# First-stage layer-norm pipeline: a deeper input ring, larger norm batches, and new schedules for statistics and norm steps

A Trainium2 kernel in raw Bass, reviewed for correctness before it was run.

## The reference

~~~python
import numpy as np
import jax
import jax.numpy as jnp
def _softmax(x, axis=-1):
    return jax.nn.softmax(x, axis=axis)
def _gelu(x):
    return jax.nn.gelu(x, approximate=True)
def _silu(x):
    return jax.nn.silu(x)
def _sigmoid(x):
    return jax.nn.sigmoid(x)
def _layernorm(x, axis=-1, eps=1e-05):
    m = jnp.mean(x, axis=axis, keepdims=True)
    v = jnp.var(x, axis=axis, keepdims=True)
    return (x - m) / jnp.sqrt(v + eps)
def _scatter_add(tgt, idx, src, axis=0):
    return tgt.at[idx].add(src)
def _segment_sum(src, seg, n):
    return jax.ops.segment_sum(src, seg, n)
kernel_name = 'mk_gnn_preln_d1_gnn_r64_c80b62'
def setup_inputs(seed: int=0):
    np.random.seed(seed)
    _w = jnp.asarray
    def _rec_inputs():
        import jax
        import jax.numpy as jnp
        _gk = jax.random.key(seed)
        x = -0.0008691 + 1 * jax.random.normal(jax.random.fold_in(_gk, 1), (50000, 128), jnp.float32)
        src = jax.random.randint(jax.random.fold_in(_gk, 2), (12500,), 0, 50000, jnp.int32)
        dst = jax.random.randint(jax.random.fold_in(_gk, 3), (12500,), 0, 50000, jnp.int32)
        _o = jnp.argsort(dst, stable=True)
        src = src[_o]
        dst = dst[_o]
        edge_attr_3 = 0.000463381 + 0.999898 * jax.random.normal(jax.random.fold_in(_gk, 12), (12500, 3), jnp.float32)
        edge_attr_32 = jax.random.uniform(jax.random.fold_in(_gk, 13), (12500, 32), jnp.float32, 0.0, 1)
        edge_attr_5 = 0.000898722 + 1.00012 * jax.random.normal(jax.random.fold_in(_gk, 14), (12500, 5), jnp.float32)
        return (x, src, dst, edge_attr_3, edge_attr_32, edge_attr_5)
    x, src, dst, edge_attr_3, edge_attr_32, edge_attr_5 = _rec_inputs()
    def _L0_gnn_setup():
        import jax, jax.numpy as jnp
        import numpy as np
        N_ATOMS, N_PAIRS, F_DIM, N_RBF = (10000, 4000, 128, 32)
        N_MLPS = 5
        def _silu(x):
            return x * jax.nn.sigmoid(x)
        def _resmlp(x, w1, b1, w2, b2, wout):
            h = x + jnp.dot(_silu(jnp.dot(_silu(x), w1) + b1), w2) + b2
            return jnp.dot(_silu(h), wout)
        key = jax.random.key(seed)
        ks = jax.random.split(key, 16)
        f_scale = F_DIM ** (-0.5)
        r_scale = N_RBF ** (-0.5)
        return {'x': jax.random.normal(ks[0], (N_ATOMS, F_DIM), dtype=jnp.float32), 'rbf': jax.random.uniform(ks[1], (N_PAIRS, N_RBF), dtype=jnp.float32), 'pij': jax.random.normal(ks[2], (N_PAIRS, 3), dtype=jnp.float32), 'dij': jax.random.normal(ks[3], (N_PAIRS, 5), dtype=jnp.float32), 'w_rs': jax.random.normal(ks[4], (N_RBF, F_DIM), dtype=jnp.float32) * r_scale, 'w_rp': jax.random.normal(ks[5], (N_RBF, F_DIM), dtype=jnp.float32) * r_scale, 'w_rd': jax.random.normal(ks[6], (N_RBF, F_DIM), dtype=jnp.float32) * r_scale, 'w_pp': jax.random.normal(ks[7], (F_DIM, 2 * F_DIM), dtype=jnp.float32) * f_scale, 'w_pd': jax.random.normal(ks[8], (F_DIM, 2 * F_DIM), dtype=jnp.float32) * f_scale, 'res_w1': jax.random.normal(ks[9], (N_MLPS, F_DIM, F_DIM), dtype=jnp.float32) * f_scale, 'res_b1': jnp.zeros((N_MLPS, F_DIM), dtype=jnp.float32), 'res_w2': jax.random.normal(ks[10], (N_MLPS, F_DIM, F_DIM), dtype=jnp.float32) * f_scale, 'res_b2': jnp.zeros((N_MLPS, F_DIM), dtype=jnp.float32), 'res_wout': jax.random.normal(ks[11], (N_MLPS, F_DIM, F_DIM), dtype=jnp.float32) * f_scale, 'idx_i': jnp.sort(jax.random.randint(ks[12], (N_PAIRS,), 0, N_ATOMS, dtype=jnp.int32)), 'idx_j': jax.random.randint(ks[13], (N_PAIRS,), 0, N_ATOMS, dtype=jnp.int32)}
    _L0_gnn_all = _L0_gnn_setup()
    _L0_gnn_in = {k: v for k, v in _L0_gnn_all.items() if k in ('w_rs', 'w_rp', 'w_rd', 'w_pp', 'w_pd', 'res_w1', 'res_b1', 'res_w2', 'res_b2', 'res_wout')}
    del _L0_gnn_all
    return {'x': x, 'src': src, 'dst': dst, 'edge_attr_3': edge_attr_3, 'edge_attr_32': edge_attr_32, 'edge_attr_5': edge_attr_5, 'L0_gnn_w_rs': _L0_gnn_in['w_rs'], 'L0_gnn_w_rp': _L0_gnn_in['w_rp'], 'L0_gnn_w_rd': _L0_gnn_in['w_rd'], 'L0_gnn_w_pp': _L0_gnn_in['w_pp'], 'L0_gnn_w_pd': _L0_gnn_in['w_pd'], 'L0_gnn_res_w1': _L0_gnn_in['res_w1'], 'L0_gnn_res_b1': _L0_gnn_in['res_b1'], 'L0_gnn_res_w2': _L0_gnn_in['res_w2'], 'L0_gnn_res_b2': _L0_gnn_in['res_b2'], 'L0_gnn_res_wout': _L0_gnn_in['res_wout']}
def reference(x, src, dst, edge_attr_3, edge_attr_32, edge_attr_5, L0_gnn_w_rs, L0_gnn_w_rp, L0_gnn_w_rd, L0_gnn_w_pp, L0_gnn_w_pd, L0_gnn_res_w1, L0_gnn_res_b1, L0_gnn_res_w2, L0_gnn_res_b2, L0_gnn_res_wout):
    import jax
    import jax.numpy as jnp
    def _L0_gnn_ref(x, rbf, pij, dij, w_rs, w_rp, w_rd, w_pp, w_pd, res_w1, res_b1, res_w2, res_b2, res_wout, idx_i, idx_j):
        import jax, jax.numpy as jnp
        import numpy as np
        N_ATOMS, N_PAIRS, F_DIM, N_RBF = (10000, 4000, 128, 32)
        N_MLPS = 5
        def _silu(x):
            return x * jax.nn.sigmoid(x)
        def _resmlp(x, w1, b1, w2, b2, wout):
            h = x + jnp.dot(_silu(jnp.dot(_silu(x), w1) + b1), w2) + b2
            return jnp.dot(_silu(h), wout)
        n = x.shape[0]
        gs = jnp.dot(rbf, w_rs)
        gp = jnp.dot(rbf, w_rp)[:, None, :] * pij[:, :, None]
        gd = jnp.dot(rbf, w_rd)[:, None, :] * dij[:, :, None]
        xx = _resmlp(x, res_w1[0], res_b1[0], res_w2[0], res_b2[0], res_wout[0])
        xs = _resmlp(x, res_w1[1], res_b1[1], res_w2[1], res_b2[1], res_wout[1])[idx_j]
        xp = _resmlp(x, res_w1[2], res_b1[2], res_w2[2], res_b2[2], res_wout[2])[idx_j]
        xd = _resmlp(x, res_w1[3], res_b1[3], res_w2[3], res_b2[3], res_wout[3])[idx_j]
        s = xx + jax.ops.segment_sum(gs * xs, idx_i, num_segments=n)
        p = jax.ops.segment_sum(gp * xp[:, None, :], idx_i, num_segments=n)
        d = jax.ops.segment_sum(gd * xd[:, None, :], idx_i, num_segments=n)
        pa, pb = jnp.split(jnp.dot(p, w_pp), 2, axis=-1)
        da, db = jnp.split(jnp.dot(d, w_pd), 2, axis=-1)
        y = s + (pa * pb).sum(-2) + (da * db).sum(-2)
        return _resmlp(y, res_w1[4], res_b1[4], res_w2[4], res_b2[4], res_wout[4])
    h = jnp.maximum(_layernorm(x, axis=-1), 0.0)
    x = x + _L0_gnn_ref(h, edge_attr_32, edge_attr_3, edge_attr_5, L0_gnn_w_rs, L0_gnn_w_rp, L0_gnn_w_rd, L0_gnn_w_pp, L0_gnn_w_pd, L0_gnn_res_w1, L0_gnn_res_b1, L0_gnn_res_w2, L0_gnn_res_b2, L0_gnn_res_wout, src, dst)
    return x
_drawn_inputs = setup_inputs
def setup_inputs(seed=0):
    import zlib
    import numpy as np
    out = dict(_drawn_inputs(seed))
    spreads = {'L0_gnn_res_b1': (0.0, 0.1), 'L0_gnn_res_b2': (0.0, 0.1)}
    factors = {}
    for name, (base, spread) in spreads.items():
        noise = np.random.default_rng([zlib.crc32(name.encode()), seed]).standard_normal(out[name].shape)
        drawn = base * np.exp(spread * noise) if base else spread * noise
        out[name] = jnp.asarray(drawn.astype(out[name].dtype))
    for name, factor in factors.items():
        out[name] = (out[name] * factor).astype(out[name].dtype)
    return out
~~~

## The kernel before

This version passed the check below.

Parts that the change does not touch are left out, as marked.

~~~python
import concourse.bass as bass
from concourse import mybir
from contextlib import ExitStack
class Step:
    def __init__(self, i, c, unroll, total):
        if isinstance(i, int):
            i, c = 0, i * unroll + c
        self.i, self.c, self.unroll, self.total = i, c, unroll, total
        self.peeled = isinstance(i, int)
    def live(self, lag=0):
        return not self.peeled or 0 <= self.c - lag < self.total
    def has(self, lag):
        return not self.peeled or self.c - lag >= 0
    def n(self, lag=0):
        return self.i * self.unroll + (self.c - lag)
    def slot(self, lag=0):
        return (self.c - lag) % self.unroll
    def uses(self, lag=0):
        return self.i + (self.c - lag) // self.unroll + 1
def alone(eng, passed):
    eng.sem_inc(passed, 1)
def run_steps(eng, body, unroll, total, first, last_lag, ahead):
    begin = -(-first // unroll)
    end = (total - ahead) // unroll
    for c in range(begin * unroll):
        body(Step(0, c, unroll, total))
    with eng.Fori(begin, end) as i:
        for c in range(unroll):
            body(Step(i, c, unroll, total))
    for c in range(end * unroll, total + last_lag):
        body(Step(0, c, unroll, total))
def load_group(eng, by_src, er, rb, nxt, s, k, TB, T, done):
    P, W = er.shape[0], by_src.shape[1]
    C = W - rb.shape[3]
    start, n = k * TB * P, min(TB, T - k * TB)
    rows = by_src[start:start + n * P, :].rearrange("(t p) w -> p t w", p=P)
    eng.dma_start(er[:, s, 0:n, 0:C], rows[:, :, 0:C]).then_inc(done, 16)
    eng.dma_start(rb[:, s, 0:n, :], rows[:, :, C:W]).then_inc(done, 16)
    eng.dma_start(nxt[:, s, 0:n], by_src[start + 1:start + n * P + 1, 0:1].rearrange("(t p) w -> p (t w)", p=P),
                  allow_slow_non_contiguous=True).then_inc(done, 16)
def gather_tile(pool, x, xg, er, s, j, done):
    pool.indirect_dma_start(
        out=xg[:, s, j, :], out_offset=None, in_=x,
        in_offset=bass.IndirectOffsetOnAxis(ap=er[:, s, j, 1:2].bitcast(mybir.dt.int32), axis=0)).then_inc(done, 16)
def gnn_kernel(nc, x, src, dst, attr3, attr32, attr5, w_rs, w_rp, w_rd, w_pp, w_pd,
               w1, b1, w2, b2, wout, out):
    fp32, i32, bf16 = mybir.dt.float32, mybir.dt.int32, mybir.dt.bfloat16
    ALU = mybir.AluOpType
    ACT = mybir.ActivationFunctionType
    AX = mybir.AxisListType
    P = 128
    N, F = x.shape
    E = src.shape[0]
    NRBF, NP3, ND5, NMLP = attr32.shape[1], attr3.shape[1], attr5.shape[1], w1.shape[0]
    EPS = 1e-5
    TB = 4
    BLOCK = TB * P
    NB = -(-N // BLOCK)
    NX = 14
    CH = 7
    OH = 49
    T = -(-E // P)
    CHUNKS = T // CH
    assert CHUNKS * CH == T
    FULL_P = E // T
    assert T <= 256 and T % OH == 0
    REST = E - FULL_P * T
    G = -(-T // TB)
    C_P = 2
    C_D = C_P + NP3
    C_RBF = C_D + ND5
    W = C_RBF + NRBF
    Q = P // TB
    assert NRBF == Q and C_RBF <= Q
    SRC_ROWS = T * P + 1
    SIDES = 2
    SPARE = 1 + TB + SIDES
    PAD = N
    LOW = 256
    xb_view = lambda row, dram: dram[row, :].rearrange("(p t) f -> p t f", t=TB)
    ctx = ExitStack()
    with ctx:
        def sb(name, shape, dt=fp32):
            return ctx.enter_context(nc.sbuf_tensor(name, shape, dt))
        def sem(name):
            return ctx.enter_context(nc.semaphore(name))
        by_low = nc.dram_tensor("edges_by_low", [P * T, W], fp32, kind="Internal").ap()
        by_src = nc.dram_tensor("edges_by_src", [SRC_ROWS, W], fp32, kind="Internal").ap()
        htab = nc.dram_tensor("node_h", [N, F], fp32, kind="Internal").ap()
        ysum = nc.dram_tensor("node_sums", [N + SPARE * P, F], fp32, kind="Internal").ap()
# ... lines 91 to 114 left out
        quad = ctx.enter_context(nc.psum_tensor("quad", [P, TB, 512], fp32))
        psum = [quad[:, j, :] for j in range(TB)] + [ctx.enter_context(nc.psum_tensor(f"bank{i}", [P, 512], fp32))[:, :] for i in range(TB, 8)]
        xin = sb("xin", [P, NX, TB, F])
        yin = sb("yin", [P, 4, TB, F])
        xn = sb("xn", [P, 4, TB, F])
        s1 = sb("s1", [P, 4, BLOCK])
        s2 = sb("s2", [P, 4, BLOCK])
        s3 = sb("s3", [P, 4, BLOCK])
        rowout = sb("rowout", [P, 4, TB, F])
        U = 4
        er = sb("er", [P, U, TB, Q])
        rb = sb("rb", [P, U, TB, NRBF])
        nxt = sb("nxt", [P, U, TB])
        rows_in = [sem(f"edge_rows_in{i}") for i in range(U)]
        gathered = [sem(f"gathered{i}") for i in range(U)]
        own = ctx.enter_context(ExitStack())
        def psb(name, shape, dt=fp32):
            return own.enter_context(nc.sbuf_tensor(name, shape, dt))
        pay = psb("pay", [P, T, W])
        st_src = psb("st_src", [P, T], i32)
        st_dst = psb("st_dst", [P, T], i32)
        st3 = psb("st3", [P, T, NP3])
        st5 = psb("st5", [P, T, ND5])
        st32 = psb("st32", [P, T, NRBF])
        digit_i = psb("digit_i", [P, T], i32)
        digit_f = psb("digit_f", [P, T])
        onehot = psb("onehot", [P, T, LOW], bf16)
        counts_h = psb("counts_h", [P, LOW], bf16)
        total = psb("total", [P, LOW])
        upto = psb("upto", [P, LOW])
        base = psb("base", [P, LOW])
        picked = psb("picked", [P, CH, LOW], bf16)
        rank_f = psb("rank_f", [P, T])
        rank_i = psb("rank_i", [P, T], i32)
        equal = psb("equal", [P, CHUNKS, CH, CH])
        earlier = psb("earlier", [P, CH, CH])
        corr = psb("corr", [P, T])
        warm = psb("warm", [P, 1])
        stat = psb("stat", [P, 16, TB, 6])
        lnt = psb("lnt", [P, 2, 6, 4 * TB])
        means = psb("means", [P, 2, 4 * TB])
        rnorm = psb("rnorm", [P, 2, 4 * TB])
        nbias = psb("nbias", [P, 2, 4 * TB])
        padrow = psb("padrow", [P, 3, W])
        groups = []
        at = P * T
        left = max(SRC_ROWS - at, 0)
        while left:
            each = 3 if left >= 3 else 1
            parts = min(P, left // each)
            groups.append((at, parts, each))
            at += parts * each
            left -= parts * each
        def load_parts(dram, tile, eng, s, per):
            n = 0
            cut = FULL_P // 16 * 16
            flat = dram.rearrange("e c -> (e c)") if len(dram.shape) == 2 else dram
            for lo, hi, size in ((0, cut, T), (cut, FULL_P, T), (FULL_P, FULL_P + 1, REST)):
                if hi > lo and size:
                    first = lo * T * per
                    eng.dma_start(tile[lo:hi, 0:size * per],
                                  flat[first:first + (hi - lo) * size * per].rearrange("(p c) -> p c", p=hi - lo)).then_inc(s, 16)
                    n += 1
            return n
        N_SRC = 3
        N_REST = 12
        class Pass:
            def __init__(self, n, onehots, bases, chunks, scatters, dram):
                self.n, self.onehots, self.bases, self.chunks, self.scatters, self.dram = n, onehots, bases, chunks, scatters, dram
            def made(self, k):
                g = k - self.onehots
                return range(OH * g, OH * (g + 1)) if 0 <= g < T // OH else range(0)
            def chunk(self, k, lag=0):
                for c in range(CHUNKS):
                    if self.chunks + 5 * c // 2 + lag == k:
                        return c
                return None
        def first_stage():
            m = 0
            BANK_X = (psum[0], psum[1], psum[2], psum[6])
            BANK_A, BANK_COUNT, BANK_RUN, BANK_O = psum[3], psum[4], psum[5], psum[7]
            passes = (Pass(0, 0, 2, 4, 5, by_low), Pass(1, 49, 51, 53, 54, by_src))
            LN_OPS = 20
            batches = [(0, 2), (2, 2)] + [(b, min(4, NB - b)) for b in range(4, NB, 4)]
            x_in = [sem(f"n_x_in{i}") for i in range(NX)]
            stored = [sem(f"n_stored{i}") for i in range(4)]
            h_stored = [sem(f"h_stored{i}") for i in range(4)]
            st_done, ln_done, xc_done, nrm_v, nrm_a = (sem("n_" + s) for s in (
                "stats_done", "norm_steps_done", "centred", "rectified_by_vector", "rectified_by_scalar"))
            xT_done, s1_done, a_done, s2_done, b_done, s3_done, o_done, row_done = (sem("n_" + s) for s in (
                "xT_done", "s1_done", "a_done", "s2_done", "b_done", "s3_done", "o_done", "row_done"))
            s_w, s_w2, s_cst, s_staged, s_src, s_edges, s_pay, s_init, s_back, s_dve = (sem(s) for s in (
                "weights_in", "edge_weights_in", "constants_made", "stages_cleared", "src_in", "edges_in",
                "payload_made", "tables_initialised", "sorted_by_low_in", "constants_derived"))
            s_dig, s_corr, s_oh, s_count, s_counts, s_total, s_base, s_run, s_pick, s_rank = (sem(s) for s in (
                "digits_made", "corrections_made", "onehots_made", "counts_done", "counts_read", "totals_done",
                "bases_made", "running_counts", "ranks_picked", "rank_indices_made"))
            s_scat = [sem(f"scattered{i}") for i in range(CH)]
            s_digit, s_key = sem("digit_steps"), sem("keys_as_integers")
            s_scan = sem("scan_steps")
            def at(b):
                return slice(N - BLOCK, N) if b == NB - 1 else slice(b * BLOCK, (b + 1) * BLOCK)
            def batch_of(b):
                return next(i for i, (s, n) in enumerate(batches) if s <= b < s + n)
            def stats_at(k):
                early = ((2, 3), (4, 5, 6, 7), (8, 9), (10, 11), (12, 13), (14,), (15,))
                blocks = early[k] if k < len(early) else (k + 9,)
                return [b for b in blocks if b < NB]
            def norm_steps_at(k):
                for B, (b, n) in enumerate(batches):
                    first, steps = ((0, 1), (0, 1), (1, 1), (3, 3))[B] if B < 4 else (b - 5, 4)
                    if B and first <= k < first + steps:
                        each = -(-LN_OPS // steps)
                        return [(B, i) for i in range(1, LN_OPS + 1) if (i - 1) // each == k - first]
                return []
            def by_scalar(b):
                k = max(b - 1, 0)
                return TB if any(ps.onehots <= k <= ps.onehots + T // OH for ps in passes) else TB // 2
            def by_vector(n):
                return sum(by_scalar(b) < TB for b in range(n))
            def picks_at(k):
                for ps in passes:
                    for half in (0, 1):
                        c = ps.chunk(k, half)
                        if c is not None:
                            return ps, c, half
                return None
            def sync(sp):
                def load_x(b):
                    s = b % NX
                    if b >= NX:
                        if by_vector(b - NX + 1):
                            sp.wait_ge(nrm_v, by_vector(b - NX + 1))
                        sp.wait_ge(nrm_a, b - NX + 1)
                    sp.dma_start(xin[:, s, :, :], xb_view(at(b), x)).then_inc(x_in[s], 16)
                def store(b):
                    s = b % 4
                    sp.wait_ge(row_done, b + 1)
                    if b == NB - 1:
                        sp.wait_ge(stored[(b - 1) % 4], 16 * ((b - 1) // 4 + 1))
                    sp.dma_start(xb_view(at(b), ysum), rowout[:, s, :, :]).then_inc(stored[s], 16)
                def store_h(b):
# ... lines 257 to 262 left out
                    sp.dma_start(xb_view(at(b), htab), xn[:, s, :, :]).then_inc(h_stored[s], 16)
                load_x(0)
                load_x(1)
                sp.wait_ge(s_staged, 1)
                assert load_parts(src, st_src[:, :], sp, s_src, 1) == N_SRC
                sp.dma_start(w1_sb[:, m, :], w1[m, :, :]).then_inc(s_w, 16)
                with nc.allow_non_contiguous_dma(reason="biases to partitions"):
                    sp.dma_start(b1_sb[:, :], b1.rearrange("m k -> k m"), allow_slow_non_contiguous=True).then_inc(s_w, 16)
                    sp.dma_start(b2_sb[:, :], b2.rearrange("m k -> k m"), allow_slow_non_contiguous=True).then_inc(s_w, 16)
                load_x(2)
                load_x(3)
                sp.dma_start(w2_sb[:, m, :], w2[m, :, :]).then_inc(s_w, 16)
                sp.dma_start(wo_sb[:, m, :], wout[m, :, :]).then_inc(s_w, 16)
                for b in range(4, 8):
                    load_x(b)
                sp.wait_ge(s_staged, 2)
                n_rest = 0
                for dram, tile, per in ((dst, st_dst, 1), (attr3, st3, NP3), (attr5, st5, ND5), (attr32, st32, NRBF)):
                    flat = tile[:, :] if per == 1 else tile[:, :, :].rearrange("p t c -> p (t c)")
                    n_rest += load_parts(dram, flat, sp, s_edges, per)
                assert n_rest == N_REST
                for b in range(8, NX):
                    load_x(b)
                store_h(0)
                store_h(1)
                for k in range(2, NB + 4):
                    if k < NB:
                        store_h(k)
                    if k == 6:
                        sp.wait_ge(s_cst, 4)
                        sp.dma_start(w1_sb[:, m + 1:, :], w1[m + 1:, :, :].rearrange("m k n -> k m n")).then_inc(s_w2, 16)
                        sp.dma_start(w2_sb[:, m + 1:, :], w2[m + 1:, :, :].rearrange("m k n -> k m n")).then_inc(s_w2, 16)
                        sp.dma_start(wo_sb[:, m + 1:, :], wout[m + 1:, :, :].rearrange("m k n -> k m n")).then_inc(s_w2, 16)
                        sp.dma_start(wpp_sb[:, :], w_pp).then_inc(s_w2, 16)
                        sp.dma_start(wpd_sb[:, :], w_pd).then_inc(s_w2, 16)
                        for j in range(TB):
                            for n, w in enumerate((w_rp, w_rd, w_rs)):
                                sp.dma_start(wr_sb[j * Q:j * Q + NRBF, n, :], w).then_inc(s_w2, 16)
                    if k == 10:
                        for row, parts, each in groups:
                            sp.dma_start(by_src[row:row + parts * each, :].rearrange("(p t) w -> p t w", t=each),
                                         padrow[0:parts, 0:each, :]).then_inc(s_init, 16)
                        for lo in range(0, SPARE, TB):
                            n = min(TB, SPARE - lo)
                            sp.dma_start(ysum[N + lo * P:N + (lo + n) * P, :].rearrange("(t p) f -> p t f", p=P),
                                         zeros[:, 0:n * F].rearrange("p (t f) -> p t f", t=n)).then_inc(s_init, 16)
                    if 0 <= k - 4 < NB:
                        store(k - 4)
                    if NX <= k + 12 < NB:
                        load_x(k + 12)
                for s in s_scat:
                    sp.wait_ge(s, 2 * 16 * CHUNKS)
                sp.wait_ge(s_init, 16 * (-(-SPARE // TB) + len(groups)))
                with nc.allow_non_contiguous_dma(reason="one word of each row"):
                    for g in (0, 1):
                        load_group(sp, by_src, er, rb, nxt, g, g, TB, T, rows_in[g])
            def gpsimd(pool):
                def keep_pace(ps, t):
                    half = 2 * ps.scatters + 5 * t // 6
                    if half % 2 == 0:
                        pool.wait_ge(xT_done, min(half // 2, NB))
                    else:
                        pool.wait_ge(b_done, min(half // 2 - 2, NB))
                def scatter(ps, c):
                    pool.wait_ge(s_rank, ps.n * CHUNKS + c + 1)
                    for j in range(CH):
                        t = c * CH + j
                        keep_pace(ps, t)
                        nc.gpsimd.indirect_dma_start(
                            out=ps.dram, out_offset=bass.IndirectOffsetOnAxis(ap=rank_i[:, t:t + 1], axis=0),
                            in_=pay[:, t, :], in_offset=None).then_inc(s_scat[j], 16)
                nc.gpsimd.iota(column[:, :], [[1, LOW]], base=0, channel_multiplier=0,
                               allow_small_or_imprecise_dtypes=True)
                nc.gpsimd.iota(part[:, :], [[0, 1]], base=0, channel_multiplier=1,
                               allow_small_or_imprecise_dtypes=True)
                nc.gpsimd.memset(zeros[:, :], 0.0).then_inc(s_cst, 1)
                nc.gpsimd.memset(st_src[:, :], PAD).then_inc(s_staged, 1)
                nc.gpsimd.memset(st_dst[:, :], 0)
                nc.gpsimd.memset(st3[:, :, :], 0.0)
                nc.gpsimd.memset(st5[:, :, :], 0.0)
                nc.gpsimd.memset(st32[:, :, :], 0.0).then_inc(s_staged, 1)
# ... lines 344 to 350 left out
                pool.wait_ge(s_cst, 3)
                nc.gpsimd.memset(padrow[:, :, 0:1], float(PAD)).then_inc(s_cst, 1)
                pool.wait_ge(s_edges, 16 * N_REST)
                nc.gpsimd.tensor_copy(pay[:, :, 0:1], st_src[:, :].unsqueeze(2))
                nc.gpsimd.tensor_copy(pay[:, :, 1:2].bitcast(i32), st_dst[:, :].unsqueeze(2))
                nc.gpsimd.tensor_copy(pay[:, :, C_P:C_D], st3[:, :, :])
                nc.gpsimd.tensor_copy(pay[:, :, C_D:C_RBF], st5[:, :, :])
                nc.gpsimd.tensor_copy(pay[:, :, C_RBF:W], st32[:, :, :]).then_inc(s_pay, 1)
                pool.wait_ge(s_pay, 1)
                for c in range(CHUNKS):
                    scatter(passes[0], c)
                for s in s_scat:
                    pool.wait_ge(s, 16 * CHUNKS)
                nc.gpsimd.dma_start(pay[:, :, :], by_low.rearrange("(p t) w -> p t w", t=T)).then_inc(s_back, 16)
                pool.wait_ge(s_back, 16)
                pool.wait_ge(s_init, 16 * (-(-SPARE // TB) + len(groups)))
                for c in range(CHUNKS):
                    scatter(passes[1], c)
                for s in s_scat:
                    pool.wait_ge(s, 2 * 16 * CHUNKS)
                for b in range(NB - 4, NB):
                    pool.wait_ge(h_stored[b % 4], 16 * (b // 4 + 1))
                pool.wait_ge(rows_in[0], 48)
                for j in range(TB):
                    gather_tile(nc.gpsimd, htab, yin, er, 0, j, gathered[0])
            def vector(dve):
                def stats(b, lo, hi):
                    s = b % NX
                    if lo == 0:
                        dve.wait_ge(x_in[s], 16 * (b // NX + 1))
                    for j in range(lo, hi):
                        last = nc.vector.bn_stats(stat[:, b % 16, j, :], xin[:, s, j, :])
                    if hi == TB:
                        last.then_inc(st_done, 1)
                def norm_step(B, i):
                    b, n = batches[B]
                    q, w, at0 = B % 2, n * TB, B * LN_OPS
                    st = stat[:, b % 16:b % 16 + n, :, :].rearrange("p b t c -> p (b t) c")
                    t = [lnt[:, q, i, 0:w] for i in range(6)]
                    mean, r, nb = means[:, q, 0:w], rnorm[:, q, 0:w], nbias[:, q, 0:w]
                    V_ = nc.vector
                    needs = {4: 1, 5: 2, 6: 4, 7: 6, 8: 6, 9: 7, 10: 9}.get(i, i - 1 if i > 10 else 0)
                    if needs:
                        dve.wait_ge(ln_done, at0 + needs)
                    if i == 1:
                        dve.wait_ge(st_done, b + n)
                        V_.tensor_tensor(t[1], st[:, :, 1], st[:, :, 4], ALU.subtract).then_inc(ln_done, 1)
                    elif i == 2:
                        V_.tensor_tensor(t[0], st[:, :, 1], st[:, :, 4], ALU.add).then_inc(ln_done, 1)
                    elif i == 3:
                        V_.tensor_tensor(t[2], st[:, :, 2], st[:, :, 5], ALU.add).then_inc(ln_done, 1)
                    elif i == 4:
                        V_.tensor_tensor(t[1], t[1], t[1], ALU.mult).then_inc(ln_done, 1)
                    elif i == 5:
                        V_.tensor_scalar(mean, t[0], 0.5, None, ALU.mult).then_inc(ln_done, 1)
                    elif i == 6:
                        V_.scalar_tensor_tensor(out=t[1], in0=t[1], scalar=F / 4.0, in1=t[2], op0=ALU.mult, op1=ALU.add).then_inc(ln_done, 1)
                    elif i == 7:
                        V_.tensor_scalar(t[2], t[1], 1.0 / F, EPS, ALU.mult, ALU.add).then_inc(ln_done, 1)
                    elif i == 8:
                        V_.tensor_scalar(t[3], t[1], -0.5 / F, -0.5 * EPS, ALU.mult, ALU.add).then_inc(ln_done, 1)
                    elif i == 9:
                        V_.tensor_single_scalar(t[4].bitcast(i32), t[2].bitcast(i32), 1, op=ALU.arith_shift_right).then_inc(ln_done, 1)
                    elif i == 10:
                        V_.tensor_scalar(t[5].bitcast(i32), t[4].bitcast(i32), -1.0, float(0x5f3759df), ALU.mult, ALU.add).then_inc(ln_done, 1)
                    elif i in (11, 14, 17):
                        V_.tensor_tensor(t[0], t[5], t[5], ALU.mult).then_inc(ln_done, 1)
                    elif i in (12, 15, 18):
                        V_.tensor_tensor(t[0], t[0], t[3], ALU.mult).then_inc(ln_done, 1)
                    elif i in (13, 16):
                        V_.scalar_tensor_tensor(out=t[5], in0=t[0], scalar=1.5, in1=t[5], op0=ALU.add, op1=ALU.mult).then_inc(ln_done, 1)
                    elif i == 19:
                        if B >= 2:
                            last = batches[B - 2][0] + batches[B - 2][1]
                            dve.wait_ge(nrm_a, last)
                            if by_vector(last):
# ... lines 427 to 430 left out
                def centre(b):
                    if b < NB and by_scalar(b) < TB:
                        B = batch_of(b)
                        q, i, s, d = B % 2, (b - batches[B][0]) * TB, b % NX, TB - by_scalar(b)
                        dve.wait_ge(ln_done, (B + 1) * LN_OPS)
                        if b >= 4:
                            dve.wait_ge(xT_done, b - 3)
                            dve.wait_ge(h_stored[b % 4], 16 * (b // 4))
                        nc.vector.tensor_tensor(xn[:, b % 4, 0:d, :], xin[:, s, 0:d, :],
                                                means[:, q, i:i + d].unsqueeze(2).to_broadcast([P, d, F]), ALU.subtract).then_inc(xc_done, 1)
                def rectify(b):
                    if b < NB and by_scalar(b) < TB:
                        B = batch_of(b)
                        q, i, d = B % 2, (b - batches[B][0]) * TB, TB - by_scalar(b)
                        dve.wait_ge(xc_done, by_vector(b + 1))
                        nc.vector.scalar_tensor_tensor(out=xn[:, b % 4, 0:d, :], in0=xn[:, b % 4, 0:d, :], scalar=0.0,
                                                       in1=rnorm[:, q, i:i + d].unsqueeze(2).to_broadcast([P, d, F]),
                                                       op0=ALU.max, op1=ALU.mult).then_inc(nrm_v, 1)
                def digits(ps):
                    n = ps.n
                    if n == 0:
                        dve.wait_ge(s_src, 16 * N_SRC)
                        nc.vector.tensor_single_scalar(digit_i[:, :], st_src[:, :], LOW - 1, op=ALU.bitwise_and).then_inc(s_digit, 1)
                    else:
                        dve.wait_ge(s_back, 16)
                        nc.vector.tensor_copy(digit_i[:, :], pay[:, :, 0]).then_inc(s_key, 1)
# ... lines 457 to 479 left out
                def totals(ps):
                    dve.wait_ge(s_total, ps.n + 1)
                    nc.vector.tensor_copy(total[:, :], BANK_COUNT[:, 0:LOW]).then_inc(s_scan, 1)
                    dve.wait_ge(s_scan, 2 * ps.n + 1)
                    nc.vector.tensor_tensor_scan(upto[:, :], total[:, :], zeros[:, 0:LOW], 0.0, ALU.add, ALU.add).then_inc(s_scan, 1)
                    dve.wait_ge(s_scan, 2 * ps.n + 2)
                    nc.vector.tensor_tensor(base[:, :], upto[:, :], total[:, :], ALU.subtract).then_inc(s_base, 1)
                def picks(ps, c, half, between):
                    n = ps.n
# ... lines 489 to 518 left out
                for k in range(NB):
                    blocks, todo, pick = stats_at(k), norm_steps_at(k), picks_at(k)
                    def next_norm_step():
                        if todo:
                            norm_step(*todo.pop(0))
                    centre(k + 1)
                    for b in blocks:
                        for j in range(TB):
                            stats(b, j, j + 1)
                            if k >= 7:
                                next_norm_step()
                        if b == blocks[0]:
                            rectify(k + 1)
                    if not blocks:
                        rectify(k + 1)
                    if pick:
                        picks(*pick, next_norm_step)
                    for ps in passes:
                        if k == ps.onehots and ps.n:
                            digits(ps)
                        if len(ps.made(k)):
                            onehots(ps, k, next_norm_step)
                        if k == ps.onehots + T // OH:
# ... lines 542 to 573 left out
            def scalar(act):
                def norm(b, j):
                    if b < NB and TB - by_scalar(b) <= j < TB:
                        B = batch_of(b)
                        q, i, s = B % 2, (b - batches[B][0]) * TB + j, b % NX
                        act.wait_ge(ln_done, (B + 1) * LN_OPS)
                        if b >= 4:
                            act.wait_ge(xT_done, b - 3)
                            if j == TB - by_scalar(b):
                                act.wait_ge(h_stored[b % 4], 16 * (b // 4))
                        ins = nc.scalar.activation(xn[:, b % 4, j, :], xin[:, s, j, :], ACT.Relu,
                                                   bias=nbias[:, q, i:i + 1], scale=rnorm[:, q, i:i + 1])
                        if j == TB - 1:
                            ins.then_inc(nrm_a, 1)
# ... lines 588 to 699 left out
        def final_stage(edges_added):
            m = NMLP - 1
            LAG = 4
            AHEAD = 4
            BANK_X = (psum[0], psum[1], psum[2], psum[6])
            BANK_A, BANK_O = psum[3], psum[7]
# ... lines 706 to 712 left out
            passed = fsem("waits_passed")
            def steps(eng, body):
                run_steps(eng, body, 4, NB, LAG + 4, LAG, AHEAD)
            def sync(sp):
                def load_x(k, lag):
                    if k.live(lag):
                        s = k.slot(lag)
                        if k.has(lag + 4):
                            sp.wait_ge(row_done, k.n(lag + 3))
                            alone(sp, passed)
                        sp.dma_start(xin[:, s, :, :], xb_view(rows_of(k)(lag), x)).then_inc(x_in[s], 16)
                def load_y(k, lag):
                    if k.live(lag):
# ... lines 726 to 730 left out
                def body(k):
                    if k.peeled and k.c == 0:
                        load_x(k, 0)
                        edges_added(sp)
                        load_y(k, 0)
                        load_y(k, -1)
                    load_y(k, -2)
                    if not k.peeled or k.c:
                        load_x(k, 0)
                steps(sp, body)
                wait_stored(sp, stored)
            def vector(dve):
                def body(k):
                    if k.live(3):
# ... lines 745 to 749 left out
                        nc.vector.tensor_tensor(rowout[:, q, :, :].rearrange("p t f -> p (t f)"), BANK_O[:, :],
                                                xin[:, q, :, :].rearrange("p t f -> p (t f)"), ALU.add).then_inc(row_done, 1)
                steps(dve, body)
            def scalar(act):
                def silu1(k):
# ... lines 755 to 783 left out
                def body(k):
# ... lines 785 to 787 left out
                    store(k)
                steps(act, body)
            def tensor(pe):
                def body(k):
# ... lines 792 to 811 left out
                    if k.live(3):
# ... lines 813 to 819 left out
                        last.then_inc(o_done, 1)
                steps(pe, body)
            return sync, None, vector, scalar, tensor
        node_stored, node_made, node_drained, node = first_stage()
# ... lines 824 to 847 left out
def edge_phase(nc, env):
    fp32, i32 = mybir.dt.float32, mybir.dt.int32
    ALU = mybir.AluOpType
    ACT = mybir.ActivationFunctionType
    AX = mybir.AxisListType
    P, F, TB, G, T, W, Q, NRBF, BLOCK = (env[n] for n in ("P", "F", "TB", "G", "T", "W", "Q", "NRBF", "BLOCK"))
# ... lines 854 to 862 left out
    MLP = (2, 3, 1)
    NC = NP3 + ND5
    SIDES = env["SIDES"]
    def tiles(k):
        return min(TB, T - k * TB)
    hT = sb("hT", [P, 2, BLOCK])
    h2 = sb("h2", [P, 3, BLOCK])
# ... lines 870 to 875 left out
    AB = sb("AB", [P, TB, 4, F])
# ... lines 877 to 889 left out
    NT = T
# ... lines 891 to 901 left out
    bsum = nc.dram_tensor("border_sums_by_tile", [G * TB, Q // SIDES, SIDES, 4 * F], fp32, kind="Internal").ap()
    ssum = nc.dram_tensor("border_s_sums_by_tile", [G * TB, Q, F], fp32, kind="Internal").ap()
    BANK_A, BANK_B, BANK_O, BANK_AB = psum[4:8]
    BANK_HT, BANK_T = psum[3], (psum[0], psum[1])
    EARLY = 20
    NE = EARLY * TB
    ITEM_STEPS = 2 + NC.bit_length() - 1
# ... lines 909 to 923 left out
    def sync(sp):
# ... lines 925 to 938 left out
        def load_items(lo, hi, done):
            for side in range(SIDES):
# ... lines 941 to 943 left out
                sp.dma_start(items_s[lo:hi, side, :], ssum[lo:hi, side, :]).then_inc(done, 16)
        with nc.allow_non_contiguous_dma(reason="first and last key of each tile"):
            for n, at in enumerate((0, P - 1, P)):
                sp.dma_start(keys[0:NT, n:n + 1], by_src[at:at + (NT - 1) * P + 1:P, 0:1],
# ... lines 948 to 989 left out
    def vector(dve):
# ... lines 991 to 1006 left out
        def message(k, m):
            if k < G:
                dve.wait_ge(o_done, 3 * k + m + 1)
                dve.wait_ge(gate_done, k + 1)
                if k >= 2:
                    if m < 2:
                        dve.wait_ge(ab_ps, TB * (k - 1))
                    else:
                        dve.wait_ge(bd_ps, k - 1)
                        dve.wait_ge(sum_done, k - 1)
                e = tiles(k) * P
                dest = mT[:, k % 2, m, :] if m < 2 else msg[:, k % 2, :, :].rearrange("p t f -> p (t f)")
                nc.vector.tensor_tensor(dest[:, 0:e], BANK_O[:, 0:e], gate[:, m, 0:e], ALU.mult).then_inc(msg_done, 1)
        def masks(t):
# ... lines 1021 to 1102 left out
        def joined_segments():
            prods = item_prod[0:NT, 0, :, :]
            for c in range(NC // 2):
                dve.wait_ge(item_c, c + 1)
                pair = psum[c].rearrange("p (c h f) -> p c h f", c=2, h=2)
                step(nc.vector.tensor_tensor(prods[:, 2 * c:2 * c + 2, :], item_half[0:NT, 0:2, :] if c % 2 == 0 else item_half[0:NT, 2:4, :],
                                             pair[0:NT, :, 1, :], ALU.mult))
                if c:
# ... lines 1111 to 1229 left out
    def tensor(pe):
# ... lines 1231 to 1247 left out
        def up(k, m):
            if k < G:
                pe.wait_ge(s1_done, k + 1)
                if m == 0:
                    pe.wait_ge(eT_done, k + 1)
                else:
                    pe.wait_ge(s2_done, 3 * k + m)
                e = tiles(k) * P
# ... lines 1256 to 1265 left out
        def gates(k):
            if k < G:
# ... lines 1268 to 1272 left out
                for m in range(3):
                    for j in range(tiles(k)):
                        rows = slice(j * Q, j * Q + NRBF)
                        out = quad[:, j, m * P:(m + 1) * P]
                        if m < 2:
                            last = nc.tensor.matmul(out, wr_sb[rows, m, :], eR[rows, q, :], start=m == 0, stop=True, skip_group_check=True)
                        else:
                            last = nc.tensor.matmul(out, eR[rows, q, :], wr_sb[rows, m, :], start=False, stop=True, skip_group_check=True)
                last.then_inc(g_ps, 1)
        def outp(k, m):
            if k < G:
# ... lines 1284 to 1290 left out
                if m < 2:
                    e = tiles(k) * P
                    last = nc.tensor.matmul(BANK_O[:, 0:e], wo_sb[:, MLP[m], :], s3[:, m, 0:e], start=True, stop=True)
                else:
                    for j in range(tiles(k)):
                        last = nc.tensor.matmul(BANK_O[:, j * P:(j + 1) * P], s3[:, m, j * P:(j + 1) * P], wo_sb[:, MLP[m], :], start=True, stop=True)
                last.then_inc(o_done, 1)
        def seg(t):
            if 0 <= t < G:
                q = t % 2
                if t + 1 < G:
                    pe.wait_ge(gate_done, t + 2)
                else:
                    pe.wait_ge(prod_done, TB * t)
                for j in range(tiles(t)):
# ... lines 1306 to 1347 left out
        def sums(t):
            if 0 <= t < G:
                pe.wait_ge(sum_done, t + 1)
                if t + 2 < G + 1:
                    pe.wait_ge(msg_done, min(3 * (t + 2), 3 * G))
                for j in range(tiles(t)):
                    last = nc.tensor.matmul(BANK_O[:, j * P:(j + 1) * P], same[:, j, :], allsum[:, 1, j, :], start=True, stop=True)
# ... lines 1355 to 1416 left out
    def edges_added(eng):
        for j in range(TB):
            eng.wait_ge(added[j], 16 * (G if j < tiles(G - 1) else G - 1))
        eng.wait_ge(item_added, 16 * SIDES)
    return edges_added, (sync, gpsimd, vector, scalar, tensor)
_PRE = "L0_gnn_"
_INS = ["x", "src", "dst", "edge_attr_3", "edge_attr_32", "edge_attr_5"] + [
    _PRE + n for n in ("w_rs", "w_rp", "w_rd", "w_pp", "w_pd", "res_w1", "res_b1", "res_w2", "res_b2", "res_wout")]
def kernel(**inputs):
# ... lines 1426 to 1431 left out
    for name in _INS:
        a = _np.ascontiguousarray(inputs[name])
        arrays[f"in_{name}_dram"] = a
        args.append(nc.dram_tensor(f"in_{name}_dram", a.shape, _mybir.dt.from_np(a.dtype), kind="ExternalInput").ap())
    out = nc.dram_tensor("out_0_dram", inputs["x"].shape, _mybir.dt.float32, kind="ExternalOutput").ap()
# ... lines 1437 to 1440 left out
~~~

## The change

The change lets the node stage run further ahead of the matmul pipeline. It keeps 20 input blocks in flight instead of 14 and moves the statistics lead gradually from 9 to 14 blocks. From block 32 on it normalises eight blocks per batch instead of four, so the 20 small norm operations are issued about half as often over wider operands. The statistics ring and the per-batch scratch tiles grow to match, and the larger batches spread their steps over five iterations.

~~~diff
--- before.py
+++ after.py
@@ -55,9 +55,9 @@
     EPS = 1e-5
     TB = 4
     BLOCK = TB * P
     NB = -(-N // BLOCK)
-    NX = 14
+    NX = 20
     CH = 7
     OH = 49
     T = -(-E // P)
     CHUNKS = T // CH
@@ -149,13 +149,13 @@
         equal = psb("equal", [P, CHUNKS, CH, CH])
         earlier = psb("earlier", [P, CH, CH])
         corr = psb("corr", [P, T])
         warm = psb("warm", [P, 1])
-        stat = psb("stat", [P, 16, TB, 6])
-        lnt = psb("lnt", [P, 2, 6, 4 * TB])
-        means = psb("means", [P, 2, 4 * TB])
-        rnorm = psb("rnorm", [P, 2, 4 * TB])
-        nbias = psb("nbias", [P, 2, 4 * TB])
+        stat = psb("stat", [P, 32, TB, 6])
+        lnt = psb("lnt", [P, 2, 6, 8 * TB])
+        means = psb("means", [P, 2, 8 * TB])
+        rnorm = psb("rnorm", [P, 2, 8 * TB])
+        nbias = psb("nbias", [P, 2, 8 * TB])
         padrow = psb("padrow", [P, 3, W])
         groups = []
         at = P * T
         left = max(SRC_ROWS - at, 0)
@@ -194,9 +194,10 @@
             BANK_X = (psum[0], psum[1], psum[2], psum[6])
             BANK_A, BANK_COUNT, BANK_RUN, BANK_O = psum[3], psum[4], psum[5], psum[7]
             passes = (Pass(0, 0, 2, 4, 5, by_low), Pass(1, 49, 51, 53, 54, by_src))
             LN_OPS = 20
-            batches = [(0, 2), (2, 2)] + [(b, min(4, NB - b)) for b in range(4, NB, 4)]
+            LARGE = 32
+            batches = [(0, 2), (2, 2)] + [(b, 4) for b in range(4, LARGE, 4)] + [(b, min(8, NB - b)) for b in range(LARGE, NB, 8)]
             x_in = [sem(f"n_x_in{i}") for i in range(NX)]
             stored = [sem(f"n_stored{i}") for i in range(4)]
             h_stored = [sem(f"h_stored{i}") for i in range(4)]
             st_done, ln_done, xc_done, nrm_v, nrm_a = (sem("n_" + s) for s in (
@@ -217,13 +218,14 @@
             def batch_of(b):
                 return next(i for i, (s, n) in enumerate(batches) if s <= b < s + n)
             def stats_at(k):
                 early = ((2, 3), (4, 5, 6, 7), (8, 9), (10, 11), (12, 13), (14,), (15,))
-                blocks = early[k] if k < len(early) else (k + 9,)
+                upto = [k + 9 + min(max(k - 7, 0) // 2, 5) for k in (k - 1, k)]
+                blocks = early[k] if k < len(early) else range(upto[0] + 1, upto[1] + 1)
                 return [b for b in blocks if b < NB]
             def norm_steps_at(k):
                 for B, (b, n) in enumerate(batches):
-                    first, steps = ((0, 1), (0, 1), (1, 1), (3, 3))[B] if B < 4 else (b - 5, 4)
+                    first, steps = ((0, 1), (0, 1), (1, 1), (3, 3))[B] if B < 4 else (b - 5, 4) if b < LARGE else (b - 6, 5)
                     if B and first <= k < first + steps:
                         each = -(-LN_OPS // steps)
                         return [(B, i) for i in range(1, LN_OPS + 1) if (i - 1) // each == k - first]
                 return []
@@ -307,10 +309,10 @@
                             sp.dma_start(ysum[N + lo * P:N + (lo + n) * P, :].rearrange("(t p) f -> p t f", p=P),
                                          zeros[:, 0:n * F].rearrange("p (t f) -> p t f", t=n)).then_inc(s_init, 16)
                     if 0 <= k - 4 < NB:
                         store(k - 4)
-                    if NX <= k + 12 < NB:
-                        load_x(k + 12)
+                    if NX <= k + NX - 2 < NB:
+                        load_x(k + NX - 2)
                 for s in s_scat:
                     sp.wait_ge(s, 2 * 16 * CHUNKS)
                 sp.wait_ge(s_init, 16 * (-(-SPARE // TB) + len(groups)))
                 with nc.allow_non_contiguous_dma(reason="one word of each row"):
@@ -378,15 +380,15 @@
                     s = b % NX
                     if lo == 0:
                         dve.wait_ge(x_in[s], 16 * (b // NX + 1))
                     for j in range(lo, hi):
-                        last = nc.vector.bn_stats(stat[:, b % 16, j, :], xin[:, s, j, :])
+                        last = nc.vector.bn_stats(stat[:, b % 32, j, :], xin[:, s, j, :])
                     if hi == TB:
                         last.then_inc(st_done, 1)
                 def norm_step(B, i):
                     b, n = batches[B]
                     q, w, at0 = B % 2, n * TB, B * LN_OPS
-                    st = stat[:, b % 16:b % 16 + n, :, :].rearrange("p b t c -> p (b t) c")
+                    st = stat[:, b % 32:b % 32 + n, :, :].rearrange("p b t c -> p (b t) c")
                     t = [lnt[:, q, i, 0:w] for i in range(6)]
                     mean, r, nb = means[:, q, 0:w], rnorm[:, q, 0:w], nbias[:, q, 0:w]
                     V_ = nc.vector
                     needs = {4: 1, 5: 2, 6: 4, 7: 6, 8: 6, 9: 7, 10: 9}.get(i, i - 1 if i > 10 else 0)
~~~

## The check

The check is the build for the chip, then a run in the instruction-level simulator with its race detector on. The run must end, and the outputs must be finite and agree with the reference within bounds. The ways it can end:

A. it passes
B. a data race: two accesses to the same memory (SBUF, PSUM or DRAM) that nothing orders, a PSUM bank conflict among them
C. a semaphore race: a wait that different increments can meet, or an increment or clear that is not ordered with a wait and can change what the wait sees
D. deadlock or hang: instructions wait on each other for ever, whether the build finds the cycle, the simulator stops, or the run times out
E. NaN or inf turns up in an output or on the way
F. wrong values: finite, but they differ from the reference by more than the check allows
G. a read of memory that was never written or still holds another tile's data, or an access out of bounds
H. the build refuses the kernel: no space, an operand or instruction that the hardware rules do not allow, or a check of the builder such as low-precision accumulation
I. the chip stops the program with an error

## The review, before the run

Sizes: N=50000 and BLOCK=512, so NB=98. T=98 and W=42.

**Input ring (`xin`, NX=20).** The opening loads cover blocks 0 to 19. In the loop `NX <= k + NX - 2 < NB` starts with block 20 at k=2 and continues without a gap. `load_x(b)` waits `nrm_a` for b-19, and `nrm_v` where the vector engine took part. That covers the ACT and DVE readers of block b-20, and its `bn_stats` through the `ln_done` chain. `x_in[s]` waits use `b // NX + 1`, one increment of 16 per trip. Safe.

**`stats_at`.** The comprehension's iterable `(k - 1, k)` is evaluated with the function's own k, and the local `upto` does not touch the SBUF tensor of that name. k=7 gives 16, k=8 gives 17, k=9 gives 18 and 19, and k=17 gives 30 and 31. From k=18 on it gives k+14. Each block appears once, in order. Block 32 is counted at k=18; its load is issued at sync k=14, after `store(10)`, so the lead closes no cycle.

**Statistics ring of 32.** Batches of eight start at 32, 40, 48 and so on, so `b % 32 + n` is at most 32. A slot is rewritten long after its batch was reduced. Safe.

**Batch scratch.** `8 * TB` columns hold w=32. The two-deep ring is guarded at step 19 by `nrm_a` of batch B-2: B=10 needs 32 blocks at k=38. Safe.

**SBUF space.** The visible tiles come to about 195 KB per partition with the new sizes. The weights and constants, partly hidden, add roughly 16 to 17 KB. The Trainium skill's SBUF page gives about 208 KiB usable. It appears to fit, with very little spare. The edge phase also loses 12 KiB to the larger `xin`.

**Norm steps: the place that deserves the least trust.** `norm_steps_at(k)` returns the steps of the first batch from 1 on whose window contains k, so the windows of the batches from 1 on must be disjoint. Batches 0 and 1 start at blocks 0 and 2. Batches 2 to 8 start at 4, 8, 12, 16, 20, 24 and 28. Batch 9 is (32, 8).
- Batch 7 (b=24) uses `(b - 5, 4)`: k=19 to 22.
- Batch 8 (b=28): k=23 to 26.
- Batch 9 (b=32) uses `(b - 6, 5)`: k=26 to 30.
- Batch 10 (b=40): k=34 to 38.

Batches 8 and 9 both claim k=26. The loop meets B=8 first and returns its steps 16 to 20. Steps 1 to 4 of batch 9 belong only to k=26, and at k=27 the filter `(i - 1) // each == k - first` selects steps 5 to 8. `todo` is rebuilt every iteration, so no visible line recovers the lost steps. The old schedule was contiguous there: 23–26, then 27–30.

At k=27, step 5 has `needs` = 2 and at0 = 9·20 = 180, so it runs `dve.wait_ge(ln_done, 182)`. Batches 0 to 8 have supplied 9·20 = 180 increments. Every visible increment of `ln_done` comes from `norm_step` on this same engine, and the next one stands behind this wait. The vector engine waits for ever.

ACT then stops at block 32 on `ln_done >= 200`. The tensor engine and the sync queue's `store_h` starve behind it, and gpsimd's `keep_pace` stops as well.

If the wait did not block, batch 9 would use `t[0..2]` that its steps 1 to 4 never wrote. The wait comes first.

**PSUM, indices, numerics.** The change does not touch banks, matmul flags, scatter indices or formulas.

Chances: A 3%, B 2%, C 1%, D 84%, E 1%, F 1%, G 1%, H 7%, I 0%.

Forecast: D

## The result

The version deadlocked.

~~~text
DeadlockException: Deadlock detected!
simulate(): machine quiescent with 16 timeline(s) still parked — deadlock:
  core 0 I-11038: parked on SemWait { wait: SyncWait { sync_type: semaphore, id: 139, ant_name: Some("n_rectified_by_vector"), wait_mode: sem_ge_imm, wait_value: Some(25), wait_reg: None }, receive_overhead_ns: 12 }
  core 0 I-1484: parked on SemWait { wait: SyncWait { sync_type: semaphore, id: 141, ant_name: Some("n_xT_done"), wait_mode: sem_ge_imm, wait_value: Some(29), wait_reg: None }, receive_overhead_ns: 8 }
  core 0 I-319: parked on SemWait { wait: SyncWait { sync_type: semaphore, id: 139, ant_name: Some("n_rectified_by_vector"), wait_mode: sem_ge_imm, wait_value: Some(25), wait_reg: None }, receive_overhead_ns: 0 }
  core 0 I-3831: parked on SemWait { wait: SyncWait { sync_type: semaphore, id: 137, ant_name: Some("n_norm_steps_done"), wait_mode: sem_ge_imm, wait_value: Some(182), wait_reg: None }, receive_overhead_ns: 7 }
  core 0 I-3832: parked on DeviceAcquire { device: Engine { engine: DVE, component: WAIT_STAGE }, role: OTHER, parts: DeviceParts { mask: 65535, mode: 0 } }
  core 0 I-3834: parked on DeviceAcquire { device: Engine { engine: DVE, component: WAIT_STAGE }, role: OTHER, parts: DeviceParts { mask: 65535, mode: 0 } }
  core 0 I-3835: parked on DeviceAcquire { device: Engine { engine: DVE, component: WAIT_STAGE }, role: OTHER, parts: DeviceParts { mask: 65535, mode: 0 } }
  core 0 I-3837: parked on DeviceAcquire { device: Engine { engine: DVE, component: WAIT_STAGE }, role: OTHER, parts: DeviceParts { mask: 65535, mode: 0 } }
  core 0 I-3838: parked on DeviceAcquire { device: Engine { engine: DVE, component: WAIT_STAGE }, role: OTHER, parts: DeviceParts { mask: 65535, mode: 0 } }
  core 0 I-3840: parked on DeviceAcquire { device: Engine { engine: DVE, component: WAIT_STAGE }, role: OTHER, parts: DeviceParts { mask: 65535, mode: 0 } }
  core 0 I-3842: parked on DeviceAcquire { device: Engine { engine: DVE, component: WAIT_STAGE }, role: OTHER, parts: DeviceParts { mask: 65535, mode: 0 } }
  core 0 I-3844: parked on DeviceAcquire { device: Engine { engine: DVE, component: WAIT_STAGE }, role: OTHER, parts: DeviceParts { mask: 65535, mode: 0 } }
  core 0 I-7457: parked on SemWait { wait: SyncWait { sync_type: semaphore, id: 141, ant_name: Some("n_xT_done"), wait_mode: sem_ge_imm, wait_value: Some(29), wait_reg: None }, receive_overhead_ns: 4 }
  Core 0: DVE waits for an instruction of its own.
  The program has branches, so an instruction said to be still to
~~~

## The repair

A later version passed the same check. Against the failing version:

~~~diff
--- before.py
+++ after.py
@@ -218,19 +218,19 @@
             def batch_of(b):
                 return next(i for i, (s, n) in enumerate(batches) if s <= b < s + n)
             def stats_at(k):
                 early = ((2, 3), (4, 5, 6, 7), (8, 9), (10, 11), (12, 13), (14,), (15,))
                 upto = [k + 9 + min(max(k - 7, 0) // 2, 5) for k in (k - 1, k)]
                 blocks = early[k] if k < len(early) else range(upto[0] + 1, upto[1] + 1)
                 return [b for b in blocks if b < NB]
             def norm_steps_at(k):
                 for B, (b, n) in enumerate(batches):
-                    first, steps = ((0, 1), (0, 1), (1, 1), (3, 3))[B] if B < 4 else (b - 5, 4) if b < LARGE else (b - 6, 5)
+                    first, steps = ((0, 1), (0, 1), (1, 1), (3, 3))[B] if B < 4 else (b - 5, 4) if b <= LARGE else (b - 6, 5)
                     if B and first <= k < first + steps:
                         each = -(-LN_OPS // steps)
                         return [(B, i) for i in range(1, LN_OPS + 1) if (i - 1) // each == k - first]
                 return []
             def by_scalar(b):
                 k = max(b - 1, 0)
                 return TB if any(ps.onehots <= k <= ps.onehots + T // OH for ps in passes) else TB // 2
             def by_vector(n):
                 return sum(by_scalar(b) < TB for b in range(n))
~~~

## Why

The fault is in `norm_steps_at`. It walks the batches in order, passes over batch 0 by its `if B`, and returns the steps of the first batch whose window `first <= k < first + steps` holds k. It works only if no two windows of the batches from 1 on overlap.

With `LARGE = 32`, the line `(b - 5, 4) if b < LARGE else (b - 6, 5)` gives these windows:
- batch 8 (b=28): first 23, four trips, k=23 to 26
- batch 9 (b=32): first 26, five trips, k=26 to 30

Both claim k=26. Batch 8 comes first in the loop, so k=26 yields its steps 16 to 20 and the function returns. For batch 9, `each` is 4, so steps 1 to 4 belong to k=26 alone. They are never emitted. At k=27 the filter yields steps 5 to 8.

Step 5 has `needs` 2, and at0 is 9·20 = 180. So it executes `dve.wait_ge(ln_done, at0 + needs)` with 182. No other wait in the printed code asks for exactly that value: only step 5 has `needs` 2, and `centre` and `norm` wait on multiples of 20. The tool prints this wait, on `n_norm_steps_done` with `wait_value: Some(182)`, followed by eight instructions parked until they can acquire the DVE's wait stage.

Code order on the vector engine at k=27:
1. `centre(28)` waits for 180 and passes, so batches 0 to 8 have given their 180.
2. `stats(41, 0, 1)` is followed by `next_norm_step()`, which is step 5. This is the waiter.
3. The rest of block 41's loop, then `rectify(28)`, stand behind it.

The increments that would have made 181 and 182 were those of the missing steps 1 and 2. The next emitted increment on `ln_done` is step 5's own, behind its wait. No other engine is shown to increment that semaphore. This is what "DVE waits for an instruction of its own" describes.

The other printed semaphore waits fit this. Vector help begins at block 4, so `by_vector(29)` is 25, and block 28's `rectify` would have been the 25th increment of `nrm_v`. Two instructions wait for that 25. Two more wait for `xT_done` at 29, which means block 28 transposed. The gpsimd `keep_pace` asks for exactly 29 at t=58 of the first pass: 2·5 + 48 = 58, halved. Which printed instruction belongs to it is not shown.

The repair changes `b < LARGE` to `b <= LARGE`. Batch 9 then gets `(27, 4)`, k=27 to 30, five steps a trip. It adjoins batch 8, and all 20 steps are emitted before `centre(32)` at k=31 asks for 200. Its step 1 needs 40 blocks of statistics, and block 39 is done at k=25. Batch 10 keeps `(34, 5)`, k=34 to 38, and later batches are eight apart, so no windows meet. This cures the cause, because the lost steps are issued again.

Nothing else changed. `NX = 20`, the 32-slot `stat` ring, the wider scratch, the batches of eight and the `stats_at` ramp all stand in the version that passed, so none of them is enough by itself to cause the deadlock.

The tool text ends early and prints 13 of 16 parked timelines. The owners of several of those waits lie in lines left out, so the order in which the other engines stopped is not settled.

## On a chip

It would hang on a chip too: the increments of the missing steps are not in the program, the later ones stand behind the wait, and the vector engine's queue is in order. This rests on the code and on the Trainium skill's "Debugging Trainium Hangs", which names an unsatisfiable set of semaphore waits as a cause of kernel hangs; no chip run is shown.

## The review in hindsight

The review found the fault, the letter and the exact wait value. The deciding step was to write out each batch's window as a range of k across the change of formula. It then asked what a first-match `return` does at the shared k=26, and carried the four lost steps forward to `dve.wait_ge(ln_done, 182)` against a supply of 180.

One step about the aftermath does not fit the printed run: "ACT then stops at block 32 on `ln_done >= 200`", with the tensor engine and `store_h` starving behind ACT. The run shows the stop at block 28, through `n_rectified_by_vector` at 25, and no printed waiter asks for 200, though three timelines are not printed. The review's step takes for granted that blocks 28 to 31 would drain. The loop shows otherwise: `next_norm_step()` is called inside the `for j in range(TB)` loop, and `rectify(k + 1)` comes after it. At k=27 block 28's rectification is therefore behind the stuck wait.

The 7% on the build reflected an SBUF estimate over hidden tiles. The build went through, and the repaired version with the same tiles passed.

## What to carry to other kernels

When a static schedule changes its formula at a boundary, write out the last window of the old formula and the first of the new one. Check that they neither overlap nor skip a step. A function that returns the first match drops the second claimant's work silently, and here the loss appeared as a semaphore count that falls short. Count the increments the schedule really emits against each absolute wait, and find what stands behind that wait in the engine's own order to see where the other engines stop.
